# TensorE warm-up step extended with fp32 identity matmuls on 32-row slices, written to the peak banks

A Trainium2 kernel in raw Bass, reviewed for correctness before it was run.

## The reference

~~~python
import numpy as np
import jax
import jax.numpy as jnp
def _softmax(x, axis=-1):
    return jax.nn.softmax(x, axis=axis)
def _gelu(x):
    return jax.nn.gelu(x, approximate=True)
def _silu(x):
    return jax.nn.silu(x)
def _sigmoid(x):
    return jax.nn.sigmoid(x)
def _layernorm(x, axis=-1, eps=1e-05):
    m = jnp.mean(x, axis=axis, keepdims=True)
    v = jnp.var(x, axis=axis, keepdims=True)
    return (x - m) / jnp.sqrt(v + eps)
def _scatter_add(tgt, idx, src, axis=0):
    return tgt.at[idx].add(src)
def _segment_sum(src, seg, n):
    return jax.ops.segment_sum(src, seg, n)
kernel_name = 'mk_decoder_preln_d1_seqx_r8_4b6805'
def setup_inputs(seed: int=0):
    np.random.seed(seed)
    _w = jnp.asarray
    def _rec_inputs():
        import jax
        import jax.numpy as jnp
        _rk = jax.random.key(seed)
        x = 7.22e-05 + 1 * jax.random.normal(jax.random.fold_in(_rk, 1), (4, 512, 128), jnp.float32)
        _lenS = 512 - jax.random.randint(jax.random.fold_in(_rk, 7), (4,), 0, max(1, 512 // 4) + 1, jnp.int32)
        _lenS2 = 77 - jax.random.randint(jax.random.fold_in(_rk, 8), (4,), 0, max(1, 77 // 4) + 1, jnp.int32)
        _ctx_1024P = jax.random.normal(jax.random.fold_in(_rk, 11), (4, 16, 128), jnp.float32)
        _ctx_1024c = jax.random.dirichlet(jax.random.fold_in(_rk, 511), 0.3 * jnp.ones((16,), jnp.float32), (4, 77))
        _ctx_1024t = jnp.einsum('bsk,bkd->bsd', _ctx_1024c, _ctx_1024P)
        _ctx_1024t = _ctx_1024t * jax.lax.rsqrt(jnp.mean(jnp.square(_ctx_1024t)) + 1e-12) * 0.953939
        ctx_1024 = 4.13588e-05 + 0.999923 * (_ctx_1024t + 0.3 * jax.random.normal(jax.random.fold_in(_rk, 611), (4, 77, 128), jnp.float32))
        _validS = jnp.arange(512)[None, :] < _lenS[:, None]
        _validS2 = jnp.arange(77)[None, :] < _lenS2[:, None]
        _causal = jnp.tril(jnp.ones((512, 512), dtype=bool))
        mask_Bx1x1xS2_bk0 = jnp.logical_not(jnp.broadcast_to(_validS2[:, None, None, :], (4, 1, 1, 77)))
        return (x, ctx_1024, mask_Bx1x1xS2_bk0)
    x, ctx_1024, mask_Bx1x1xS2_bk0 = _rec_inputs()
    def _L0_attn_setup():
        import jax, jax.numpy as jnp
        import numpy as np
        B, T, C = (2, 256, 128)
        N = 16
        D = C // N
        key = jax.random.key(seed)
        ks = jax.random.split(key, 5)
        s = 1.0 / np.sqrt(C)
        return {'x': jax.random.normal(ks[0], (B, T, C), dtype=jnp.float32), 'Wq': jax.random.normal(ks[1], (C, C), dtype=jnp.float32) * s, 'bq': jnp.zeros((C,), dtype=jnp.float32), 'Wk': jax.random.normal(ks[2], (C, C), dtype=jnp.float32) * s, 'bk': jnp.zeros((C,), dtype=jnp.float32), 'Wv': jax.random.normal(ks[3], (C, C), dtype=jnp.float32) * s, 'bv': jnp.zeros((C,), dtype=jnp.float32), 'Wp': jax.random.normal(ks[4], (C, C), dtype=jnp.float32) * s, 'bp': jnp.zeros((C,), dtype=jnp.float32)}
    _L0_attn_all = _L0_attn_setup()
    _L0_attn_in = {k: v for k, v in _L0_attn_all.items() if k in ('Wq', 'bq', 'Wk', 'bk', 'Wv', 'bv', 'Wp', 'bp')}
    del _L0_attn_all
    def _L0_xattn_setup():
        import jax, jax.numpy as jnp
        import numpy as np
        B, S, D, H = (4, 256, 128, 16)
        DH = D // H
        def _split_heads(x):
            b, s, _ = x.shape
            return x.reshape(b, s, H, DH).transpose(0, 2, 1, 3)
        key = jax.random.key(seed)
        ks = jax.random.split(key, 8)
        scale = 1.0 / np.sqrt(D)
        return {'query': jax.random.normal(ks[0], (B, S, D), jnp.float32), 'key': jax.random.normal(ks[1], (B, S, D), jnp.float32), 'value': jax.random.normal(ks[2], (B, S, D), jnp.float32), 'mask': jax.random.randint(ks[3], (B, 1, 1, S), 0, 2).astype(jnp.bool_), 'Wq': jax.random.normal(ks[4], (D, D), jnp.float32) * scale, 'Wk': jax.random.normal(ks[5], (D, D), jnp.float32) * scale, 'Wv': jax.random.normal(ks[6], (D, D), jnp.float32) * scale, 'Wo': jax.random.normal(ks[7], (D, D), jnp.float32) * scale}
    _L0_xattn_all = _L0_xattn_setup()
    _L0_xattn_in = {k: v for k, v in _L0_xattn_all.items() if k in ('Wq', 'Wk', 'Wv', 'Wo')}
    del _L0_xattn_all
    def _L0_ffn_setup():
        import jax, jax.numpy as jnp
        import numpy as np
        B, S, D, E, K = (4, 256, 128, 8, 2)
        EPS, W_THRES, TEMP = (0.0001, 0.1, 1.0)
        key = jax.random.key(seed)
        k1, k2, k3, k4, k5 = jax.random.split(key, 5)
        x = jax.random.normal(k1, (B, S, D), dtype=jnp.float32)
        gate_W = jax.random.normal(k2, (D, E), dtype=jnp.float32) * 0.02
        gate_b = jnp.zeros((E,), dtype=jnp.float32)
        expert_W = jax.random.normal(k3, (E, D, D), dtype=jnp.float32) * 0.02
        expert_b = jnp.zeros((E, D), dtype=jnp.float32)
        return {'x': x, 'gate_W': gate_W, 'gate_b': gate_b, 'expert_W': expert_W, 'expert_b': expert_b}
    _L0_ffn_all = _L0_ffn_setup()
    _L0_ffn_in = {k: v for k, v in _L0_ffn_all.items() if k in ('gate_W', 'gate_b', 'expert_W', 'expert_b')}
    del _L0_ffn_all
    return {'x': x, 'ctx_1024': ctx_1024, 'mask_Bx1x1xS2_bk0': mask_Bx1x1xS2_bk0, 'L0_attn_Wq': _L0_attn_in['Wq'], 'L0_attn_bq': _L0_attn_in['bq'], 'L0_attn_Wk': _L0_attn_in['Wk'], 'L0_attn_bk': _L0_attn_in['bk'], 'L0_attn_Wv': _L0_attn_in['Wv'], 'L0_attn_bv': _L0_attn_in['bv'], 'L0_attn_Wp': _L0_attn_in['Wp'], 'L0_attn_bp': _L0_attn_in['bp'], 'L0_xattn_Wq': _L0_xattn_in['Wq'], 'L0_xattn_Wk': _L0_xattn_in['Wk'], 'L0_xattn_Wv': _L0_xattn_in['Wv'], 'L0_xattn_Wo': _L0_xattn_in['Wo'], 'L0_ffn_gate_W': _L0_ffn_in['gate_W'], 'L0_ffn_gate_b': _L0_ffn_in['gate_b'], 'L0_ffn_expert_W': _L0_ffn_in['expert_W'], 'L0_ffn_expert_b': _L0_ffn_in['expert_b']}
def reference(x, ctx_1024, mask_Bx1x1xS2_bk0, L0_attn_Wq, L0_attn_bq, L0_attn_Wk, L0_attn_bk, L0_attn_Wv, L0_attn_bv, L0_attn_Wp, L0_attn_bp, L0_xattn_Wq, L0_xattn_Wk, L0_xattn_Wv, L0_xattn_Wo, L0_ffn_gate_W, L0_ffn_gate_b, L0_ffn_expert_W, L0_ffn_expert_b):
    import jax
    import jax.numpy as jnp
    def _L0_attn_ref(x, Wq, bq, Wk, bk, Wv, bv, Wp, bp):
        import jax, jax.numpy as jnp
        import numpy as np
        B, T, C = (2, 256, 128)
        N = 16
        D = C // N
        Bx, Tx, Cx = x.shape
        q = (x @ Wq + bq).reshape(Bx, Tx, N, D).transpose(0, 2, 1, 3)
        k = (x @ Wk + bk).reshape(Bx, Tx, N, D).transpose(0, 2, 1, 3)
        v = (x @ Wv + bv).reshape(Bx, Tx, N, D).transpose(0, 2, 1, 3)
        scores = jnp.einsum('bntd,bnsd->bnts', q, k) / jnp.sqrt(jnp.float32(D))
        causal = jnp.tril(jnp.ones((Tx, Tx), dtype=bool))
        scores = jnp.where(causal[None, None], scores, -jnp.inf)
        attn = jax.nn.softmax(scores, axis=-1)
        out = jnp.einsum('bnts,bnsd->bntd', attn, v)
        out = out.transpose(0, 2, 1, 3).reshape(Bx, Tx, Cx)
        return out @ Wp + bp
    def _L0_xattn_ref(query, key, value, mask, Wq, Wk, Wv, Wo):
        import jax, jax.numpy as jnp
        import numpy as np
        B, S, D, H = (4, 256, 128, 16)
        DH = D // H
        def _split_heads(x):
            b, s, _ = x.shape
            return x.reshape(b, s, H, DH).transpose(0, 2, 1, 3)
        q = _split_heads(query @ Wq.T)
        k = _split_heads(key @ Wk.T)
        v = _split_heads(value @ Wv.T)
        scores = jnp.einsum('bhqd,bhkd->bhqk', q, k) / np.sqrt(DH).astype(np.float32)
        scores = jnp.where(mask, jnp.float32(-1000000000.0), scores)
        attn = jax.nn.softmax(scores, axis=-1)
        ctx = jnp.einsum('bhqk,bhkd->bhqd', attn, v)
        ctx = ctx.transpose(0, 2, 1, 3).reshape(query.shape[0], -1, H * DH)
        return ctx @ Wo.T
    def _L0_ffn_ref(x, gate_W, gate_b, expert_W, expert_b):
        import jax, jax.numpy as jnp
        import numpy as np
        B, S, D, E, K = (4, 256, 128, 8, 2)
        EPS, W_THRES, TEMP = (0.0001, 0.1, 1.0)
        scores = jnp.maximum((x @ gate_W + gate_b) / TEMP, EPS)
        p = jax.nn.softmax(scores, axis=-1)
        _, topk_idx = jax.lax.top_k(p, K)
        topk_mask = jax.nn.one_hot(topk_idx, E, dtype=p.dtype).sum(-2) > 0
        w = jnp.maximum(p, W_THRES)
        w_gather = jnp.take_along_axis(w, topk_idx, axis=-1)
        total = jax.lax.stop_gradient(w_gather.sum(-1, keepdims=True))
        w = w / total
        comb = jnp.where(topk_mask, w, jnp.zeros_like(w))
        y = jnp.einsum('bsd,edf->bsef', x, expert_W) + expert_b
        out = jnp.einsum('bsef,bse->bsf', y, comb) / K
        return out
    x = x + _L0_attn_ref(_layernorm(x, axis=-1), L0_attn_Wq, L0_attn_bq, L0_attn_Wk, L0_attn_bk, L0_attn_Wv, L0_attn_bv, L0_attn_Wp, L0_attn_bp)
    x = x + _L0_xattn_ref(_layernorm(x, axis=-1), ctx_1024, ctx_1024, mask_Bx1x1xS2_bk0, L0_xattn_Wq, L0_xattn_Wk, L0_xattn_Wv, L0_xattn_Wo)
    x = x + _L0_ffn_ref(_layernorm(x, axis=-1), L0_ffn_gate_W, L0_ffn_gate_b, L0_ffn_expert_W, L0_ffn_expert_b)
    return x
_drawn_inputs = setup_inputs
def setup_inputs(seed=0):
    import zlib
    import numpy as np
    out = dict(_drawn_inputs(seed))
    spreads = {'L0_attn_bq': (0.0, 0.519),
     'L0_attn_bk': (0.0, 0.8),
     'L0_attn_bv': (0.0, 0.1),
     'L0_attn_bp': (0.0, 0.1),
     'L0_ffn_gate_b': (0.0, 0.1),
     'L0_ffn_expert_b': (0.0, 0.27)}
    factors = {}
    for name, (base, spread) in spreads.items():
        noise = np.random.default_rng([zlib.crc32(name.encode()), seed]).standard_normal(out[name].shape)
        drawn = base * np.exp(spread * noise) if base else spread * noise
        out[name] = jnp.asarray(drawn.astype(out[name].dtype))
    for name, factor in factors.items():
        out[name] = (out[name] * factor).astype(out[name].dtype)
    return out
~~~

## The kernel before

This version passed the check below.

Parts that the change does not touch are left out, as marked.

~~~python
from contextlib import ExitStack
import numpy as np
import concourse.bass as bass
from concourse import mybir
F32 = mybir.dt.float32
BF16 = mybir.dt.bfloat16
U8 = mybir.dt.uint8
ALU = mybir.AluOpType
ACT = mybir.ActivationFunctionType
X_AXIS = mybir.AxisListType.X
B, S, D, H, E = 4, 512, 128, 16, 8
DH = D // H
S2 = 77
T = S // 128
PAIRS = H // 2
SCALE = float(1.0 / np.sqrt(np.float32(DH)))
MASKED = -1.0e9
FUTURE = -3.0e38
FLOOR, LEAST_WEIGHT, TOP_K = 1e-4, 0.1, 2
LN_EPS = 1e-5
VW = DH + 1
SLOT_ROWS = 6 * DH
MAX_ROW, ROWS = 96, 102
MASK_ROW, XMAX_ROW, XROWS = 96, 99, 105
Q_PARTS = (0, 0, 0, 1, 1, 2)
K_PARTS = (0, 1, 2, 0, 1, 0)
STACK_DMAS = 2 * len(Q_PARTS)
PEAKS = ([(0, [(p, None) for p in (2 * i, 2 * i + 1)]) for i in range(2)]
         + [(1, [(p, None)]) for p in range(4)]
         + [(t, [(p, s)]) for t in (2, 3) for p in range(4) for s in range(2)])
XPEAKS = [(t, h, n) for t in range(T) for h, n in ((0, 6), (6, 5), (11, 5))]
SCORES = ([[(0, j, 0)] for j in range(4)]
          + [[(0, j, 3), (128, j, 1)] for j in range(4)]
          + [[(0, j, 2), (256, j + 1, 2)] for j in (0, 2)])
PLACE = {(kt, j): (u, col) for u, unit in enumerate(SCORES) for col, j, kt in unit}
VALUES = [((0,), 1), ((1, 3), 3), ((2,), 4)]
XPROBS = 6
UNITS, PEAK_BANKS = 3, 2
SUMMED_BY_DVE = ((B - 1, 1), (B - 1, 3))
COSTS = {
# ... lines 41 to 56 left out
DMAS = {"split_q": 12, "split_k": 12, "split_xq": 12, "turn_peaks": 2, "turn_xpeaks": 2, "context_keys": 13,
        "split_context": 12}
DMA_TIME, WARM_TIME, WARM_SLACK, LOADED, HOP = 0.6, 0.48, 0.27, 0.22, 0.08
REST_DELAY, K_DELAY, XQ_DELAY, MAX_DELAY, XMAX_DELAY, CAUSAL_DELAY = 1.1, 0.76, 1.07, 2.89, 2.13, 1.3
VALUES_AFTER = (6, 9, 13)
ORDER = ("cross", "peaks", "experts", "prepare", "attend")
# ... lines 63 to 194 left out
MISC_KINDS = ("context_keys", "context_values", "turn_x", "project_q", "project_k", "project_v", "turn_peaks",
              "mix", "turn_mix", "add_attention", "project_xq", "turn_xpeaks", "xvalues", "xmix", "gate",
              "turn_gate", "expert_bias")
UNIT_KINDS, PEAK_KINDS = ("scores", "xscores", "expert"), ("peak", "xpeak")
# ... lines 199 to 201 left out
SCHEDULE = plan()
def uses(*kinds):
    return {x: n + 1 for n, x in enumerate(x for x in SCHEDULE if x[0] in kinds)}
MISC = uses(*MISC_KINDS)
UNIT = uses(*UNIT_KINDS)
PEAK = uses(*PEAK_KINDS)
MIX = uses("take_mix")
STATS = uses("ln_stats")
NORM = uses("ln_norm")
NORMS = list(NORM)
MISC_OF_ACT = ("turn_x", "project_q", "project_k", "project_xq", "turn_peaks", "turn_xpeaks", "turn_mix",
               "turn_gate", "xvalues", "context_values")
MISC_OF_DVE = ("context_keys", "project_v", "mix", "xmix", "add_attention", "gate", "expert_bias")
def decoder_layer(nc, x, ctx_t, mask, wq, bq, wk, bk, wv, bv, wp, bp, xwq, xwk, xwv, xwo,
                  gate_w, gate_b, expert_w, expert_b, out):
    with ExitStack() as stack:
        def sb(name, shape, dt=F32):
            return stack.enter_context(nc.sbuf_tensor(name, shape, dt))
        def psum(name, shape):
            return stack.enter_context(nc.psum_tensor(name, shape, F32))
        def sem(name):
            return stack.enter_context(nc.semaphore(name))
        peak_ps = psum("peak_ps", [128, PEAK_BANKS, 512])
        unit_ps = psum("unit_ps", [128, UNITS, 512])
        mix_ps = psum("mix_ps", [128, 512])
# ... lines 227 to 235 left out
        mask_s = sb("mask_s", [128, B * S2], U8)
        ident = sb("ident", [128, 128])
        ident_b = sb("ident_b", [128, 128], BF16)
        causal = sb("causal", [128, 4, 128], BF16)
# ... lines 240 to 314 left out
        FIRST = [(wq_s[:], wq), (bq_s[:], bq), (wk_s[:], wk), (bk_s[:], bk), (wv_s[:], wv),
                 (bv_s[:], bv.partition_broadcast(128))]
        REST = [(xwk_s[:], xwk), (ctx_s[:], ctx_t), (mask_s[:], mask.partition_broadcast(128)), (xwv_s[:], xwv),
# ... lines 318 to 320 left out
        N_REST = len(REST)
        CLEARED = ["ones_b", "minus_half", "ident", "k_stack", "causal", "v_s", "xk_stack", "xv_s", "expert_b_s",
                   "rank"]
        N_XK = STACK_DMAS + 3 + 6
        def wait_cleared(eng, name):
            eng.wait_ge(cleared, CLEARED.index(name) + 1)
        PROJECTED = {"project_q": "q", "project_k": "k", "project_xq": "x"}
        SPLIT = {"split_q": "q", "split_k": "k", "split_xq": "x"}
        def wide(a):
            return a[:].unsqueeze(2).broadcast_to([128, T, E])
        def wait_misc_taken(eng, use):
            eng.wait_ge(misc_taken[use % 2], (use + 1) // 2)
# ... lines 333 to 336 left out
        def peak_bank(step):
            return peak_ps[:, PEAK[step] % PEAK_BANKS, :]
        def unit_bank(step):
            return unit_ps[:, UNIT[step] % UNITS]
        @block.sync
        def _(sp):
# ... lines 343 to 361 left out
            for step in SCHEDULE:
# ... lines 363 to 370 left out
                elif kind == "context_keys":
# ... lines 372 to 379 left out
                    for s in range(2):
                        for i in range(3):
                            sp.dma_start(xk_stack[MASK_ROW + i:MASK_ROW + i + 1, s],
                                         neg_parts[0:1, i].unsqueeze(1).broadcast_to([1, PAIRS, B * S2])
                                         ).then_inc(xk_stacked, 16)
                elif kind == "split_context":
# ... lines 386 to 408 left out
        def _(pool):
# ... lines 410 to 419 left out
            gp.memset(minus_half[:], -0.5).then_inc(cleared, 1)
            link(gp.memset(ident[:], 0.0))
            link(gp.affine_select(out=ident[:], in_=ident[:], compare_op=ALU.not_equal, fill=1.0, base=0,
                                  pattern=[[-1, 128]], channel_multiplier=1))
            gp.tensor_copy(ident_b[:], ident[:]).then_inc(cleared, 1)
            def leave_rest(n, use, cols):
                wait_misc_taken(pool, use)
# ... lines 427 to 577 left out
                    act.wait_ge(shifted_ready, b + 1)
                    ac.activation(g["exp"][:], g["shifted"][:], ACT.Exp).then_inc(exp_ready, 1)
                elif kind == "turn_gate":
                    ac.copy(comb_t[:], misc[0:T * E, 0:128]).then_inc(taken, 1)
        @block.vector
        def _(dve):
            ve = nc.vector
            chain = [0]
            def link(ins):
                chain[0] += 1
                ins.then_inc(dve_chain, 1)
                dve.wait_ge(dve_chain, chain[0])
            for step in SCHEDULE:
                kind, b, k = step
                if kind in MISC_OF_DVE:
                    dve.wait_ge(misc_full, MISC[step])
                    misc, taken = misc_banks[:, MISC[step] % 2], misc_taken[MISC[step] % 2]
                if kind == "context_keys":
                    dve.wait_ge(rest_loaded, 16 * N_REST)
                    wait_cleared(dve, "rank")
                    ve.tensor_scalar(keep[:], mask_s[:], -1.0, 1.0, ALU.mult, ALU.add)
                    link(ve.tensor_scalar(neg[:], mask_s[:], MASKED, None, ALU.mult))
                    for i in range(2):
                        link(ve.tensor_copy(neg_parts[:, i], neg[:]))
                        link(ve.tensor_tensor(neg[:], neg[:], neg_parts[:, i], ALU.subtract))
                    ve.tensor_copy(neg_parts[:, 2], neg[:]).then_inc(mask_split, 1)
                    ve.tensor_tensor(full["x"][:, 0:B * S2], misc[:, 0:B * S2], keep[:], ALU.mult).then_inc(taken, 1)
                elif kind == "ln_stats":
                    n = 3 * b + k
                    if k == 0:
                        dve.wait_ge(x_loaded[b], 16)
                    for t in range(T):
                        last = ve.bn_stats(stats[:, n, t], state[:, b, t])
                    link(last)
                    for t in range(T):
                        last = ve.bn_aggr(moments[:, n, t], stats[:, n, t])
                    link(last)
                    ve.tensor_scalar(var[:, n], moments[:, n, :, 1], LN_EPS, None, ALU.add).then_inc(var_ready, 1)
                elif kind == "ln_norm":
                    n = 3 * b + k
                    i = NORM[step]
                    dve.wait_ge(rstd_ready, STATS[("ln_stats", b, k)])
                    if i > 2:
                        dve.wait_ge(misc_full, MISC[("turn_x", *NORMS[i - 3][1:])])
                    for t in range(T):
                        last = ve.tensor_scalar(normed[:, i % 2, t], state[:, b, t], moments[:, n, t, 0:1],
                                                rstd[:, n, t:t + 1], ALU.subtract, ALU.mult)
                    last.then_inc(norm_ready, 1)
                    if n == 0:
                        ve.memset(k_stack[:, 0, 1].bitcast(F32), 0.0).then_inc(cleared_later, 1)
                        ve.memset(mix_ps[:], 0.0).then_inc(cleared_later, 1)
                        ve.memset(k_stack[:, 1].bitcast(F32), 0.0).then_inc(cleared_later, 1)
                elif kind == "project_v":
                    if b == 0:
                        dve.wait_ge(first_loaded, 16 * len(FIRST))
                        wait_cleared(dve, "v_s")
                    if b >= 2:
                        dve.wait_ge(values_done, 12 * (b - 1))
                    ve.tensor_tensor(v_s[:, b % 2, :, :, 0:DH], misc.rearrange("p (t h d) -> p t h d", t=T, h=H),
                                     bv_s[:].rearrange("p (h d) -> p h d", h=H).unsqueeze(1).broadcast_to([128, T, H, DH]),
                                     ALU.add).then_inc(taken, 1)
                elif kind == "peak":
                    f, u = k
                    t, heads = PEAKS[u]
                    width = 128 * (t + 1)
                    n = sum(1 if s is not None else 2 for _, s in heads)
                    p0, s0 = heads[0]
                    dst = peaks[:, f, t].rearrange("p a s -> p (a s)")[:, 2 * p0 + (s0 or 0):2 * p0 + (s0 or 0) + n]
                    dve.wait_ge(peak_full, PEAK[step])
                    ve.tensor_reduce(dst, peak_bank(step)[:, 0:n * width].rearrange("p (h k) -> p h k", h=n),
                                     X_AXIS, ALU.max, negate=True).then_inc(peak_taken, 1)
                elif kind == "xpeak":
                    t, h, n = XPEAKS[k]
                    dve.wait_ge(peak_full, PEAK[step])
                    ve.tensor_reduce(xpeaks[:, t].rearrange("p a s -> p (a s)")[:, h:h + n],
                                     peak_bank(step)[:, 0:n * S2].rearrange("p (h k) -> p h k", h=n),
                                     X_AXIS, ALU.max, negate=True).then_inc(peak_taken, 1)
                elif kind in ("split_peaks", "split_xpeaks"):
                    if kind == "split_peaks":
                        src, left, dst, done = peaks[:, k], peak_rest[:, k], peak_parts[:, k], peaks_split
                        last_peak = ("peak", b, (k, len(PEAKS) - 1))
                        prior = ("turn_peaks", b - 1, k)
                    else:
                        src, left, dst, done = xpeaks[:], xpeak_rest[:], xpeak_parts[:], xpeaks_split
                        last_peak = ("xpeak", b, len(XPEAKS) - 1)
                        prior = ("turn_xpeaks", b - 1, k)
                    part = [dst[:, :, :, i, :].rearrange("p t s a -> p t a s") for i in range(3)]
                    dve.wait_ge(peak_taken, PEAK[last_peak])
                    if b:
                        dve.wait_ge(misc_full, MISC[prior])
                    link(ve.tensor_copy(part[0], src))
                    link(ve.tensor_tensor(left, src, part[0], ALU.subtract))
                    link(ve.tensor_copy(part[1], left))
                    ve.tensor_tensor(part[2], left, part[1], ALU.subtract).then_inc(done, 1)
                elif kind in ("mix", "xmix"):
                    i = int(kind == "xmix")
                    ps = misc.rearrange("p (t j c) -> p t j c", t=T, j=4)
                    if k == 0 and b:
                        dve.wait_ge(misc_full, MISC[("turn_mix", b - 1, i)])
                    link(ve.reciprocal(share[:, i], ps[:, :, :, DH]))
                    ve.tensor_tensor(mixed[:, i, :, 32 * k:32 * k + 32].rearrange("p t (j d) -> p t j d", j=4),
                                     ps[:, :, :, 0:DH], share[:, i].unsqueeze(3).broadcast_to([128, T, 4, DH]),
                                     ALU.mult).then_inc(taken, 1)
                elif kind == "add_attention":
                    st = state[:, b].rearrange("p t d -> p (t d)")
                    if k == 0:
                        link(ve.tensor_tensor(state[:, b], state[:, b], bp_s[:].unsqueeze(1).broadcast_to([128, T, D]),
                                              ALU.add))
                    ve.tensor_tensor(st, misc, st, ALU.add).then_inc(taken, 1)
                    wait_misc_taken(dve, MISC[step])
                elif kind == "expert_bias":
                    st = state[:, b].rearrange("p t d -> p (t d)")
                    ve.tensor_tensor(st, misc, st, ALU.add).then_inc(taken, 1)
                elif kind == "gate":
                    link(ve.tensor_tensor(g["scores"][:], misc[:, 0:T * E].rearrange("p (t e) -> p t e", t=T),
                                          gate_b_s[:].unsqueeze(1).broadcast_to([128, T, E]), ALU.add))
                    ve.tensor_scalar(g["scores"][:], g["scores"][:], FLOOR, None, ALU.max).then_inc(taken, 1)
                    wait_misc_taken(dve, MISC[step])
                    link(ve.tensor_reduce(g1["max"][:], g["scores"][:], X_AXIS, ALU.max))
                    ve.tensor_tensor(g["shifted"][:], g["scores"][:], wide(g1["max"]), ALU.subtract
                                     ).then_inc(shifted_ready, 1)
                elif kind == "choose":
                    dve.wait_ge(exp_ready, b + 1)
                    if b:
                        dve.wait_ge(misc_full, MISC[("turn_gate", b - 1, 0)])
                    link(ve.tensor_reduce(g1["sum"][:], g["exp"][:], X_AXIS, ALU.add))
                    link(ve.reciprocal(g1["inv"][:], g1["sum"][:]))
                    link(ve.tensor_tensor(g["p"][:], g["exp"][:], wide(g1["inv"]), ALU.mult))
                    for p, top, tied, ranked, best, one in (
                            ("p", "top", "tied", "ranked", "best", "first"),
                            ("left", "top2", "tied2", "ranked2", "best2", "second")):
                        link(ve.tensor_reduce(g1[top][:], g[p][:], X_AXIS, ALU.max))
                        link(ve.tensor_tensor(g[tied][:], g[p][:], wide(g1[top]), ALU.is_ge))
                        link(ve.tensor_tensor(g[ranked][:], g[tied][:], rank[:], ALU.mult))
                        link(ve.tensor_reduce(g1[best][:], g[ranked][:], X_AXIS, ALU.max))
                        link(ve.tensor_tensor(g[one][:], g[ranked][:], wide(g1[best]), ALU.is_ge))
                        if p == "p":
                            link(ve.scalar_tensor_tensor(out=g["left"][:], in0=g["first"][:], scalar=-4.0,
                                                         in1=g["p"][:], op0=ALU.mult, op1=ALU.add))
                    link(ve.tensor_tensor(g["chosen"][:], g["first"][:], g["second"][:], ALU.add))
                    link(ve.tensor_scalar(g["floored"][:], g["p"][:], LEAST_WEIGHT, None, ALU.max))
                    link(ve.tensor_tensor(g["kept"][:], g["floored"][:], g["chosen"][:], ALU.mult))
                    link(ve.tensor_reduce(g1["total"][:], g["kept"][:], X_AXIS, ALU.add))
                    link(ve.reciprocal(g1["inv_total"][:], g1["total"][:]))
                    ve.scalar_tensor_tensor(out=g["comb"][:], in0=g["kept"][:], scalar=1.0 / TOP_K,
                                            in1=wide(g1["inv_total"]), op0=ALU.mult, op1=ALU.mult
                                            ).then_inc(comb_ready, 1)
                    dve.wait_ge(comb_ready, b + 1)
                elif kind == "expert":
                    dve.wait_ge(unit_full, UNIT[step])
                    t, half = divmod(k, 2)
                    n = T * b + t
                    if n >= 2:
                        dve.wait_ge(y_summed, summed_by_pool(n - 1))
                    ve.tensor_tensor(yw[:, t % 2, 4 * half:4 * half + 4], unit_bank(step).rearrange("p (e d) -> p e d", d=D),
                                     g["comb"][:, t, 4 * half:4 * half + 4].unsqueeze(2).broadcast_to([128, E // 2, D]),
                                     ALU.mult).then_inc(unit_taken[UNIT[step] % UNITS], 1)
                elif kind == "sum_experts" and (b, k) in SUMMED_BY_DVE:
                    wait_unit_taken(dve, ("expert", b, 2 * k))
                    wait_unit_taken(dve, ("expert", b, 2 * k + 1))
                    link(ve.tensor_reduce(y_total[:], yw[:, k % 2].rearrange("p e d -> p d e"), X_AXIS, ALU.add))
                    ve.tensor_tensor(state[:, b, k], y_total[:], state[:, b, k], ALU.add
                                     ).then_inc(y_summed_by_dve, 1)
        @block.tensor
        def _(pe):
            te = nc.tensor
            def misc_bank(use):
                return misc_banks[:, use % 2]
            def misc_free(use):
                if use > 2:
                    wait_misc_taken(pe, use - 2)
            def unit_free(step):
                n = UNIT[step]
                if n > UNITS:
                    pe.wait_ge(unit_taken[n % UNITS], (n - 1) // UNITS)
            def peak_free(step):
                if PEAK[step] > PEAK_BANKS:
                    pe.wait_ge(peak_taken, PEAK[step] - PEAK_BANKS)
            def product(weight, moving, use, tiles=False):
                misc_free(use)
                misc = misc_bank(use)
                if not tiles:
                    last = te.matmul(misc, weight[:], moving, start=True, stop=True)
                else:
                    cols = weight.shape[-1]
                    for t in range(T):
                        last = te.matmul(misc[:, cols * t:cols * t + cols], moving[:, 128 * t:128 * t + 128],
                                         weight[:], start=True, stop=True)
                last.then_inc(misc_full, 1)
            for step in SCHEDULE:
                kind, b, k = step
                use = MISC.get(step, 0)
                misc = misc_bank(use)
                if kind == "warm":
                    if ("xpeak", B - 1, len(XPEAKS) - 1) in SCHEDULE[:b]:
                        pe.wait_ge(peak_taken, PEAK[("xpeak", B - 1, len(XPEAKS) - 1)])
                    else:
                        wait_cleared(pe, "ones_b")
                    for _ in range(k):
                        te.matmul(peak_ps[:, 0], ones_b[:, 0:128], ones_b[:], start=True, stop=True)
                elif kind == "context_keys":
                    pe.wait_ge(rest_loaded, 16 * N_REST)
                    misc_free(use)
                    te.matmul(misc[:, 0:B * S2], xwk_s[:], ctx_s[:], start=True, stop=True).then_inc(misc_full, 1)
                elif kind == "context_values":
                    misc_free(use)
                    te.matmul(misc[0:S2, 0:D], ctx_s[:, S2 * b:S2 * b + S2], xwv_s[:], start=True, stop=True
                              ).then_inc(misc_full, 1)
                elif kind == "turn_x":
                    i = NORM[("ln_norm", b, k)]
                    if b == 0 and k == 0:
                        wait_cleared(pe, "ident")
                    pe.wait_ge(norm_ready, i)
                    misc_free(use)
                    for t in range(T):
                        last = te.transpose(misc[:, 128 * t:128 * t + 128], normed[:, i % 2, t], ident[:])
                    last.then_inc(misc_full, 1)
                elif kind == "project_q":
                    wait_misc_taken(pe, MISC[("turn_x", b, 0)])
                    if b == 0:
                        pe.wait_ge(first_loaded, 16 * len(FIRST))
                    product(wq_s, normed_t[0][:], use)
                elif kind == "project_k":
                    product(wk_s, normed_t[0][:], use)
                elif kind == "project_v":
                    product(wv_s, normed_t[0], use, tiles=True)
                elif kind == "project_xq":
                    wait_misc_taken(pe, MISC[("turn_x", b, 1)])
                    product(xwq_s, normed_t[1][:], use)
                elif kind == "gate":
                    wait_misc_taken(pe, MISC[("turn_x", b, 2)])
                    product(gate_w_s, normed_t[2], use, tiles=True)
                elif kind == "peak":
                    f, u = k
                    t, heads = PEAKS[u]
                    width = 128 * (t + 1)
                    if u == 0:
                        if b == 0:
                            wait_cleared(pe, "causal")
                        pe.wait_ge(stacked["q"][b % 2], 16 * STACK_DMAS * (b // 2 + 1))
                        pe.wait_ge(stacked["k"][b % 2], 16 * STACK_DMAS * (b // 2 + 1))
                    peak_free(step)
                    bank = peak_bank(step)
                    n = sum(1 if s is not None else 2 for _, s in heads)
                    diagonal = bank[:, 0:n * width].rearrange("p (h k) -> p h k", h=n)[:, :, width - 128:width]
                    te.matmul(diagonal, ident_b[:], causal[:, 0:n], start=True, stop=False, skip_group_check=True)
                    for i, (p, s) in enumerate(heads):
                        q = q_stack[0:MAX_ROW, b % 2, 4 * f + p, 128 * t:128 * t + 128]
                        if s is None:
                            keys = k_stack[0:MAX_ROW, b % 2, :, 4 * f + p, 0:width]
                            dst = bank[:, 2 * width * i:2 * width * (i + 1)].rearrange("p (s k) -> p s k", s=2)
                        else:
                            keys = k_stack[0:MAX_ROW, b % 2, s, 4 * f + p, 0:width]
                            dst = bank[:, 0:width]
                        last = te.matmul(dst, q, keys, start=False, stop=(i == len(heads) - 1), skip_group_check=True)
                    last.then_inc(peak_full, 1)
                elif kind == "xpeak":
                    t, h, n = XPEAKS[k]
                    if k == 0:
                        pe.wait_ge(stacked["x"][b % 2], 16 * STACK_DMAS * (b // 2 + 1))
                        pe.wait_ge(xk_stacked, 16 * N_XK)
                    peak_free(step)
                    for i in range(n):
                        p, s = (h + i) // 2, (h + i) % 2
                        last = te.matmul(peak_bank(step)[:, S2 * i:S2 * i + S2],
                                         xq_stack[0:XMAX_ROW, p, 128 * t:128 * t + 128],
                                         xk_stack[0:XMAX_ROW, s, p, S2 * b:S2 * b + S2], start=True, stop=True)
                    last.then_inc(peak_full, 1)
                elif kind in ("turn_peaks", "turn_xpeaks"):
                    self_attention = kind == "turn_peaks"
                    src = peak_parts[:, k] if self_attention else xpeak_parts[:]
                    rows = 24 if self_attention else 48
                    pe.wait_ge(peaks_split if self_attention else xpeaks_split, 2 * b + k + 1 if self_attention else b + 1)
                    misc_free(use)
                    for t in range(T):
                        last = te.transpose(misc[0:rows, 64 * t:64 * t + 64].bitcast(BF16),
                                            src[:, t].rearrange("p s i a -> p (s i a)"), ident_b[:])
                    last.then_inc(misc_full, 1)
                elif kind == "scores":
                    grp, u = k
                    if (b, grp, u) == (0, 0, 0):
                        pe.wait_ge(ones_stacked, 16 * 4)
                        pe.wait_ge(cleared_later, 2)
                    if u == 0 and grp % 2 == 0:
                        pe.wait_ge(max_stacked[grp // 2], 32 * (b + 1))
                    unit_free(step)
                    for col, j, kt in SCORES[u]:
                        h = 4 * grp + j
                        p, s = h // 2, h % 2
                        n = S - 128 * kt
                        last = te.matmul(unit_bank(step)[:, col:col + n], k_stack[0:ROWS, b % 2, s, p, 128 * kt:128 * kt + 128],
                                         q_stack[0:ROWS, b % 2, p, 128 * kt:S], start=True, stop=True)
                    last.then_inc(unit_full, 1)
                elif kind == "values":
                    grp, v = k
                    tiles, u = VALUES[v]
                    pe.wait_ge(causal_done, 5 * (4 * b + grp) + u + 1)
                    if v == 0:
                        if MIX[("take_mix", b, grp)] > 1:
                            pe.wait_ge(mix_taken, MIX[("take_mix", b, grp)] - 1)
                        wait_misc_taken(pe, MISC[("project_v", b, 0)])
                    for kt in tiles:
                        for j in range(4):
                            unit, col = PLACE[(kt, j)]
                            last = te.matmul(mix_ps[32 * j:32 * j + VW, 128 * kt:S], v_s[:, b % 2, kt, 4 * grp + j],
                                             probs[:, grp % 2, unit, col:col + S - 128 * kt],
                                             start=(kt == 0), stop=(kt == 2), skip_group_check=True)
                    last.then_inc(values_done, 1)
                elif kind == "xscores":
                    if k == 0:
                        pe.wait_ge(xmax_stacked, 32 * (b + 1))
                    unit_free(step)
                    te.matmul(unit_bank(step)[0:S2], xk_stack[0:XROWS, k % 2, k // 2, S2 * b:S2 * b + S2],
                              xq_stack[0:XROWS, k // 2], start=True, stop=True).then_inc(unit_full, 1)
                elif kind == "xvalues":
                    for h in range(4 * k, 4 * k + 4):
                        wait_unit_taken(pe, ("xscores", b, h))
                    misc_free(use)
                    for j in range(4):
                        last = te.matmul(misc[32 * j:32 * j + VW, :], xv_s[0:S2, b, 4 * k + j],
                                         xprobs[0:S2, (H * b + 4 * k + j) % XPROBS], start=True, stop=True)
                    last.then_inc(misc_full, 1)
                elif kind in ("mix", "xmix"):
                    i = int(kind == "xmix")
                    if i:
                        wait_misc_taken(pe, MISC[("xvalues", b, k)])
                    else:
                        pe.wait_ge(mix_taken, MIX[("take_mix", b, k)])
                    misc_free(use)
                    for t in range(T):
                        last = te.transpose(misc[:, 128 * t:128 * t + 128], mix_t[:, i, 128 * t:128 * t + 128],
                                            ident[:])
                    last.then_inc(misc_full, 1)
                elif kind == "turn_mix":
                    wait_misc_taken(pe, MISC[("xmix" if k else "mix", b, 3)])
                    misc_free(use)
                    for t in range(T):
                        last = te.transpose(misc[:, 128 * t:128 * t + 128], mixed[:, k, t], ident[:])
                    last.then_inc(misc_full, 1)
                elif kind == "add_attention":
                    wait_misc_taken(pe, MISC[("turn_mix", b, k)])
                    product(xwo_s if k else wp_s, mixed_t[:, k], use, tiles=True)
                elif kind == "turn_gate":
                    pe.wait_ge(comb_ready, b + 1)
                    misc_free(use)
                    te.transpose(misc[0:T * E, 0:128], g["comb"][:].rearrange("p t e -> p (t e)"), ident[:]
                                 ).then_inc(misc_full, 1)
                elif kind == "expert_bias":
                    wait_misc_taken(pe, MISC[("turn_gate", b, 0)])
                    if b == 0:
                        pe.wait_ge(biases_loaded, 16 * T)
                    misc_free(use)
                    for t in range(T):
                        last = te.matmul(misc[:, D * t:D * t + D], comb_t[:], expert_b_s[:, t], start=True, stop=True)
                    last.then_inc(misc_full, 1)
                elif kind == "expert":
                    unit_free(step)
                    t, half = divmod(k, 2)
                    te.matmul(unit_bank(step), normed_t[2][:, 128 * t:128 * t + 128],
                              expert_w_s[:, 4 * half:4 * half + 4].rearrange("d e f -> d (e f)"),
                              start=True, stop=True).then_inc(unit_full, 1)
def kernel(**inputs):
    import concourse.bacc as bacc
    from concourse.bass_utils import run_bass_kernel_spmd
    a = {k: np.asarray(v) for k, v in inputs.items()}
    def by_slot(w):
        return w.reshape(*w.shape[:-1], PAIRS, 2, DH).swapaxes(-3, -2).swapaxes(-2, -1).reshape(w.shape)
    arrays = {
        "x": a["x"],
        "ctx_t": a["ctx_1024"].transpose(2, 0, 1).reshape(D, B * S2),
        "mask": a["mask_Bx1x1xS2_bk0"].reshape(B * S2),
        "wq": by_slot(a["L0_attn_Wq"]), "bq": by_slot(a["L0_attn_bq"]).reshape(D, 1),
        "wk": by_slot(a["L0_attn_Wk"]), "bk": by_slot(a["L0_attn_bk"]).reshape(D, 1),
        "wv": a["L0_attn_Wv"], "bv": a["L0_attn_bv"],
        "wp": a["L0_attn_Wp"], "bp": a["L0_attn_bp"],
        "xwq": by_slot(a["L0_xattn_Wq"].T), "xwk": by_slot(a["L0_xattn_Wk"].T),
        "xwv": a["L0_xattn_Wv"].T, "xwo": a["L0_xattn_Wo"].T,
        "gate_w": a["L0_ffn_gate_W"], "gate_b": a["L0_ffn_gate_b"],
        "expert_w": a["L0_ffn_expert_W"], "expert_b": a["L0_ffn_expert_b"],
    }
    arrays = {k: np.ascontiguousarray(v) for k, v in arrays.items()}
    nc = bacc.Bacc("TRN2", target_bir_lowering=False, num_devices=1)
    args = [nc.dram_tensor(f"in_{k}", v.shape, mybir.dt.from_np(v.dtype), kind="ExternalInput").ap()
            for k, v in arrays.items()]
    out = nc.dram_tensor("out", (B, S, D), F32, kind="ExternalOutput").ap()
    names = list(arrays)
    decoder_layer(nc, **dict(zip(names, args)), out=out)
    r = run_bass_kernel_spmd(nc, [{f"in_{k}": v for k, v in arrays.items()}], core_ids=[0])
    return r.results[0]["out"]
~~~

## The change

The warm step keeps TensorE busy while it would otherwise wait, so that its clock stays up. After the existing bf16 `ones_b` products, the change adds four fp32 matmuls, one for each 32-partition slice of `ident`, so that every row group of the array is exercised. Their 512-column outputs alternate between the two banks of `peak_ps`. That memory is scratch at this point, and the step first waits until `ident` has been built.

~~~diff
--- before.py
+++ after.py
@@ -774,8 +774,11 @@
                     else:
                         wait_cleared(pe, "ones_b")
                     for _ in range(k):
                         te.matmul(peak_ps[:, 0], ones_b[:, 0:128], ones_b[:], start=True, stop=True)
+                    wait_cleared(pe, "ident")
+                    for r in range(4):
+                        te.matmul(peak_ps[:, r % 2], ident[32 * r:32 * r + 32, 0:128], ident[32 * r:32 * r + 32, 0:128].unsqueeze(1).broadcast_to([32, 4, 128]), start=True, stop=True)
                 elif kind == "context_keys":
                     pe.wait_ge(rest_loaded, 16 * N_REST)
                     misc_free(use)
                     te.matmul(misc[:, 0:B * S2], xwk_s[:], ctx_s[:], start=True, stop=True).then_inc(misc_full, 1)
~~~

## The check

The check is the build for the chip, then a run in the instruction-level simulator with its race detector on. The run must end, and the outputs must be finite and agree with the reference within bounds. The ways it can end:

A. it passes
B. a data race: two accesses to the same memory (SBUF, PSUM or DRAM) that nothing orders, a PSUM bank conflict among them
C. a semaphore race: a wait that different increments can meet, or an increment or clear that is not ordered with a wait and can change what the wait sees
D. deadlock or hang: instructions wait on each other for ever, whether the build finds the cycle, the simulator stops, or the run times out
E. NaN or inf turns up in an output or on the way
F. wrong values: finite, but they differ from the reference by more than the check allows
G. a read of memory that was never written or still holds another tile's data, or an access out of bounds
H. the build refuses the kernel: no space, an operand or instruction that the hardware rules do not allow, or a check of the builder such as low-precision accumulation
I. the chip stops the program with an error

## The review, before the run

**Row tiles and banks (least trust).** For `r` = 0..3, `ident[32 * r:32 * r + 32, 0:128]` is both the stationary operand and, broadcast, the moving operand. K is 32 and the operands start at partitions 0, 32, 64 and 96. The four matmuls therefore sit in four different row groups of the array.

The destination is `peak_ps[:, r % 2]`, so r=0 and r=2 write bank 0, and r=1 and r=3 write bank 1. Each output covers all 128 partitions, hence all four quadrants, and all 512 columns.

The Trainium skill's page "TensorE: Matmul & The Clock Gate" says matmuls in distinct row groups run concurrently and start about 4 ns apart. By that figure r=2 starts about 8 ns after r=0. A 512-column stream lasts at least 213 ns at 2.4 GHz, and fp32 is not faster, so r=0 is still writing bank 0. The pair r=1, r=3 meets in bank 1 in the same way.

The Trainium skill's page "PSUM — Partial Sum Buffer" says two TensorE writes from different row tiles of one tiling mode into one bank and quadrant collide, with an error at four or more fp32 columns. Software must order them. Nothing in the loop does: there is no `then_inc` and no `pe.wait_ge` between the four matmuls. Alternating two banks separates only neighbours, and four concurrent tiles need four banks.

No other matmul shown moves between row groups. `values` and `xvalues` place heads at `32 * j` of the output, which are column tiles in different quadrants. `expert_bias` has K=32 from `comb_t`, but always at row group 0. The baseline's pass therefore says nothing about this pattern. The doubt is whether the simulator's detector models row-tile concurrency or treats all TensorE writes as in order.

**Bank 1 against VectorE.** The old warm step touched only bank 0. If the last `xpeak` precedes the step, PE waits on `peak_taken` for it. That `xpeak` depends on the last batch's self-attention, so it is the last use of the peak banks, and the wait covers both. Otherwise the step waits only for `ones_b`. That was safe for bank 0 only if such steps come before the first peak, when bank 1 is also untouched. `plan()` is not shown, so a small doubt remains.

**`ident`.** Pool does a memset, a linked `affine_select`, then `gp.tensor_copy(ident_b[:], ident[:]).then_inc(cleared, 1)`. `CLEARED.index("ident") + 1` is 3, so PE waits for `cleared` >= 3. The copy is issued after the linked `affine_select`, so `ident` is complete by then. `turn_x` already uses the same wait. No later writer of `ident` is shown.

**Deadlock and counts.** Pool builds `ident` in its opening lines, before the `leave_rest` helper that waits for misc banks. The new wait should close no cycle. The new matmuls increment nothing, so every count is unchanged.

**Stale data.** The next `peak` opens its bank with `start=True` on the diagonal, which clears the written bits of the bank. Its later matmuls then overwrite or add correctly. Each `xpeak` matmul has `start=True`. The warm output is never read, and its values are finite.

**Shapes and build rules.** K=32 and M=128 fit, and N=4*128=512 fp32 fills exactly one bank. Both operands are fp32 and share a start partition. The output view is [128, 512] while the moving view is [32, 4, 128]. Elsewhere the author makes such views match, so a strict shape check in the builder is a minor risk. Start partition 96 is a legal row group.

**Numerics.** No value that reaches `out` is changed.

Chances: A 0.32, B 0.56, C 0.01, D 0.01, E 0.01, F 0.01, G 0.01, H 0.06, I 0.01.
Forecast: B

## The result

The version failed with a data race.

~~~text
PsumBankConflict: PSUM bank conflict (core 0): PE WRITE(peak_ps) and the earlier PE WRITE(peak_ps) both use PSUM bank 0, partitions 0-31, and nothing orders them: the earlier instruction is PE instruction #7 and engine PE is only synchronized with PE instructions through #0. PSUM collision: two Tensor Engine matmuls from different row tiles (stationary operands at SBUF partitions 0 and 64, tiling mode 32x128) write the same PSUM bank quadrant (partitions 0-127 and 0-127) without ordering. The PE array runs different row tiles of one tiling mode concurrently; on trn2 this is NRT error 1004 (PSUM_COLLISION) at 4 or more fp32 columns per matmul and silently wrong sums at 1-2 columns. Order the two with a semaphore wait, or put them on different banks. (neuron-cc's scheduler fences such pairs, in a pass concourse does not run; Tile serializes the accesses to each PSUM bank.)
Prior Instruction I-3074 :  PE Matmult wait:S[cleared]>=3 out=[dt.float32@peak_ps_set:[[1024, 128], [1, 512]]] in=[dt.float32@ident_set:[[128, 32], [0, 4], [1, 128]], dt.float32@ident_set:[[128, 32], [1, 128]]] start_tensor_calc=True stop_tensor_calc=True tile_size=(32, 128) tile_position=(0, 0) 
Current Instruction I-3076 :  PE Matmult out=[dt.float32@peak_ps_set:[[1024, 128], [1, 512]]] in=[dt.float32@ident_set+8192:[[128, 32], [0, 4], [1, 128]], dt.float32@ident_set+8192:[[128, 32], [1, 128]]] start_tensor_calc=True stop_tensor_calc=True tile_size=(32, 128) tile_position=(64, 0) 
~~~

## The repair

A later version passed the same check. Against the failing version:

~~~diff
--- before.py
+++ after.py
@@ -769,21 +769,21 @@
                 use = MISC.get(step, 0)
                 misc = misc_bank(use)
                 if kind == "warm":
                     if ("xpeak", B - 1, len(XPEAKS) - 1) in SCHEDULE[:b]:
                         pe.wait_ge(peak_taken, PEAK[("xpeak", B - 1, len(XPEAKS) - 1)])
                     else:
                         wait_cleared(pe, "ones_b")
                     for _ in range(k):
                         te.matmul(peak_ps[:, 0], ones_b[:, 0:128], ones_b[:], start=True, stop=True)
-                    wait_cleared(pe, "ident")
-                    for r in range(4):
-                        te.matmul(peak_ps[:, r % 2], ident[32 * r:32 * r + 32, 0:128], ident[32 * r:32 * r + 32, 0:128].unsqueeze(1).broadcast_to([32, 4, 128]), start=True, stop=True)
+                    if ("xpeak", B - 1, len(XPEAKS) - 1) not in SCHEDULE[:b]: wait_cleared(pe, "ident")
+                    for r in range(4 * (b < 3)):
+                        te.matmul((unit_ps[:, r] if r < 3 else peak_ps[:, 1]), ident[32 * r:32 * r + 32, 0:128], ident[32 * r:32 * r + 32, 0:128].unsqueeze(1).broadcast_to([32, 4, 128]), start=True, stop=True)
                 elif kind == "context_keys":
                     pe.wait_ge(rest_loaded, 16 * N_REST)
                     misc_free(use)
                     te.matmul(misc[:, 0:B * S2], xwk_s[:], ctx_s[:], start=True, stop=True).then_inc(misc_full, 1)
                 elif kind == "context_values":
                     misc_free(use)
                     te.matmul(misc[0:S2, 0:D], ctx_s[:, S2 * b:S2 * b + S2], xwv_s[:], start=True, stop=True
                               ).then_inc(misc_full, 1)
                 elif kind == "turn_x":
~~~

## Why

**The fault.** It is in the two lines `for r in range(4):` and `te.matmul(peak_ps[:, r % 2], ident[32 * r:32 * r + 32, 0:128], ...)`. The operands of trip `r` start at partition `32 * r` and span 32 partitions. The four matmuls therefore sit in four row tiles of the array, at row positions 0, 32, 64 and 96.

The output index has only two values. Trips 0 and 2 write `peak_ps[:, 0]`, and trips 1 and 3 write `peak_ps[:, 1]`. Each output is 128 partitions by 512 fp32 columns, which is all four quadrants of a whole 2 KiB bank. Two different row tiles are thus aimed at the same bank and the same quadrants.

Nothing orders the pair. The only wait in the added code, `wait_cleared(pe, "ident")`, stands before the loop. None of the four matmuls carries an increment, and PE waits on nothing between them. Program order on PE is not enough, because different row tiles run at the same time.

**The message matched to the loop.** The prior instruction, I-3074, carries `wait:S[cleared]>=3`, reads `ident_set` with no offset and has `tile_position=(0, 0)`. That is trip r=0. The current one, I-3076, reads `ident_set+8192`. With 128 elements to a row, 8192 / 128 = 64, which agrees with `tile_position=(64, 0)`, so it is trip r=2. Both write `peak_ps` in PSUM bank 0. The message says PE is synchronized with PE instructions only through #0, while the earlier write is #7.

Trips 1 and 3 repeat the pattern in bank 1. The report names the first pair only, so that second pair is read from the code.

**The repair.** The line that removes the fault, wherever the four trips still run, is the new output `(unit_ps[:, r] if r < 3 else peak_ps[:, 1])`. Rows 0 to 2 go to the three banks of `unit_ps`, and row 3 goes to bank 1 of `peak_ps`. Four row tiles now have four banks. The mapping is the same in every warm step, so a bank is never shared with another 32-row tile from an earlier warm step either. This is a cure: the writes no longer meet, rather than merely passing unseen.

`range(4 * (b < 3))` belongs to the new placement. The repaired matmuls write `unit_ps` without calling `unit_free`, which is sound only while no `scores`, `xscores` or `expert` result is live there. `SCHEDULE[:b]` suggests that `b` of a warm step is its place in the schedule. On that reading, `b < 3` keeps the extra matmuls to the very start.

If some warm step has `b < 3`, this limit alone would not have cured the race, since a step that still ran four trips with `r % 2` would collide (not run alone). If none has, the limit leaves the extra matmuls out altogether.

The condition put around `wait_cleared(pe, "ident")` has nothing to do with the race. It drops a wait from late warm steps that no longer issue the `ident` matmuls.

**Not settled.** `plan()` is left out, so the evidence does not show which warm steps have `b < 3`, nor what else comes that early. A semaphore wait between trips that share a bank is the other remedy the message names; it was not run here. Whether the failing version's writes to bank 1 were also unsafe against VectorE in some warm step was not reached, because the run stopped at the first conflict.

## On a chip

It would do harm on a chip: the Trainium skill's page "PSUM — Partial Sum Buffer" reports error 1004 for two TensorE writes from different row tiles of one tiling mode into one bank and quadrant at four or more fp32 columns, and here there are 512. The warm output is never read and later users open their banks with `start=True`, so by the code the expected damage is the error status rather than a wrong value in `out`; no run on a chip is shown.

## The review in hindsight

The review named the cause and the letter. The deciding step was to list the row position and the bank of each trip side by side: "r=0 and r=2 write bank 0, and r=1 and r=3 write bank 1". It then noted that no `then_inc` or `pe.wait_ge` stands between them. The reported pair is the r=0 and r=2 pair it worked out. Observing that no other matmul shown changes row group was also useful, since it kept the baseline's pass from counting as evidence.

There is one real gap. When it looked for colliding TensorE writes, the review paired only the four new matmuls with each other. The `ones_b` products just before them also write `peak_ps[:, 0]`, with no wait on their completion, and trip r=0 follows into that bank. That pair needed its own line: if `ones_b` spans more than 32 partitions (its declaration is left out), the operands differ in tiling mode, whereas the tool's message speaks of row tiles of one mode. The report did not name that pair.

## What to carry to other kernels

When a matmul's operands are sliced to fewer than 128 partitions at varying start partitions, write down the row tile and the output bank and quadrants of every matmul. Any two different row tiles of one tiling mode that share a bank and quadrant need separate banks or quadrants, or a wait or an explicit drain between them, because PE program order does not keep them apart. Rotating over fewer banks than there are row tiles is not enough on its own, even for scratch output that nobody reads. If a repair moves scratch writes into another buffer's banks, check that buffer's own free and full waits as well.
